# A change to a kernel

A Trainium2 kernel in raw Bass. Each change is traced through the code before it is run; then its result is given, and at the end why.

## The inputs

From the reference program:

~~~python
kernel_name = 'mk_xattn_ffn_d2_seqx_r8_659a2a'
~~~

The reference program's inputs, by name, type and shape:

~~~text
x: float32 [16, 56, 256]
ctx_2048: float32 [16, 1500, 256]
L0_xattn_Wq: float32 [256, 256]
L0_xattn_bq: float32 [256]
L0_xattn_Wkv: float32 [256, 512]
L0_xattn_bkv: float32 [512]
L0_xattn_Wp: float32 [256, 256]
L0_xattn_bp: float32 [256]
L0_ffn_gate_w: float32 [256, 32]
L0_ffn_wg: float32 [32, 256, 96]
L0_ffn_wu: float32 [32, 256, 96]
L0_ffn_wd: float32 [32, 96, 256]
L0_ffn_sg: float32 [256, 192]
L0_ffn_su: float32 [256, 192]
L0_ffn_sd: float32 [192, 256]
L1_xattn_decay: float32 []
L1_xattn_W_in: float32 [256, 256]
L1_xattn_b_in: float32 [256]
L1_xattn_W_out: float32 [256, 256]
L1_xattn_b_out: float32 [256]
L1_xattn_gamma: float32 [256]
L1_xattn_beta: float32 [256]
L1_ffn_router_w: float32 [8, 256]
L1_ffn_w1: float32 [8, 352, 256]
L1_ffn_w2: float32 [8, 256, 176]
~~~

## The kernel

This version passes the check below. Parts that the changes do not touch are left out, as marked.

~~~python
import math
from contextlib import ExitStack
import concourse.bass as bass
from concourse import mybir
BATCH, SEQ, DIM = 16, 56, 256
TOK = BATCH * SEQ
LCTX = 1500
NKEY = BATCH * LCTX
HEADS, HDIM = 16, 16
P = 128
NC = DIM // P
TT = 2 * SEQ
NTT = TOK // TT
HALF = TOK // 2
TPH = HALF // TT
KT = 125
# ... lines 17 to 19 left out
VGEN = 2 * GEN
CT = 24
CK = CT * KT
NCH = NKEY // CK
QB = P
NQB = TOK // QB
SB = 500
NPIECE = CK // SB
# ... lines 28 to 33 stand in the diff
HROWS = PARTS * HDIM
QROWS = HDIM + HROWS
SROWS = 6
MROWS = SROWS + HROWS
ROWS1 = 64
QUAD = 32
# ... lines 40 to 47 left out
BANK = 512
ROUND = 12582912.0
HALFWORD = 8388608.0 + 25600.0
OFFSET = 1024.0
QMAX = 127.0
EPS = 1e-5
LOG255 = math.log(255.0)
TINY = 1e-8
def build(nc, t):
    f32, bf16, f16 = mybir.dt.float32, mybir.dt.bfloat16, mybir.dt.float16
    ALU, ACT, AX = mybir.AluOpType, mybir.ActivationFunctionType, mybir.AxisListType
    pe, act, dve, pool, sp = nc.tensor, nc.scalar, nc.vector, nc.gpsimd, nc.sync
    ctx = ExitStack()
    stages = [ctx]
    def semaphore(name):
        return stages[-1].enter_context(nc.semaphore(name))
    def stage(program):
        with ExitStack() as own:
            stages.append(own)
            program()
            nc.all_engine_barrier()
            stages.pop()
    def two(name):
        return [semaphore(f"{name}{u}") for u in range(2)]
    def sbuf(st, name, shape, dt=f32):
        return st.enter_context(nc.sbuf_tensor(name, shape, dt))
    def psum(st, name, shape, dt=f32):
        return st.enter_context(nc.psum_tensor(name, shape, dt))
# ... lines 76 to 78 left out
    def dve_done(ins):
        ins.then_inc(dve_wrote, 1)
        dve.wait_ge(dve_wrote, 1).then_inc(dve_wrote, -1)
    def pool_done(ins):
        ins.then_inc(pool_wrote, 1)
        pool.wait_ge(pool_wrote, 1).then_inc(pool_wrote, -1)
# ... lines 85 to 87 left out
    NROWS = HEADS * QROWS
    k_rows = scratch("k_rows", (NROWS, NKEY), bf16)
    t_rows = scratch("t_rows", (SROWS, NBATCH, HEADS * TBATCH, KT), bf16)
    q_rows = scratch("q_rows", (NROWS, TOK), bf16)
    q_scale = scratch("q_scale", (TOK, HEADS), f32)
# ... lines 93 to 95 left out
    def token_tiles(x):
        return x.rearrange("(t p) d -> p t d", p=TT)
    def bcast(vec, n):
        return vec.rearrange("(a n) -> a n", a=1).to_broadcast([n, vec.shape[0]])
    def halves_of(w):
        return w.rearrange("(c p) n -> p c n", p=P)
    ident = sbuf(ctx, "ident", [P, P])
    ident_b = sbuf(ctx, "ident_b", [P, P], bf16)
    resid = sbuf(ctx, "resid", [TT, NTT, DIM])
# ... lines 105 to 108 left out
    av = sbuf(ctx, "av", [P, HALF])
    hT = sbuf(ctx, "hT", [P, NC, TOK])
    wp = sbuf(ctx, "wp", [P, NC, DIM])
    unit_max = sbuf(ctx, "unit_max", [QB, NQB, NCH * NPIECE])
# ... lines 113 to 120 stand in the diff
    vr = sbuf(key_st, "vr", [KT, CT, HDIM])
    vt0 = sbuf(key_st, "vt0", [KT, CT, HDIM], f16)
    e_home = sbuf(key_st, "e_home", [P, SLOTS, 2, HALF])
    less = sbuf(key_st, "less", [KT, QUAD], f16)
    sq = sbuf(key_st, "sq", [QB, NQB, HEADS])
    run_max = sbuf(key_st, "run_max", [QB, NQB])
    shift = sbuf(key_st, "shift", [QB, NQB])
    shift_parts = sbuf(key_st, "shift_parts", [QB, NQB, SROWS], bf16)
    decay = sbuf(key_st, "decay", [P, 1])
    vr_ld, vr_free, vt_ready = semaphore("vr_ld"), semaphore("vr_free"), semaphore("vt_ready")
# ... lines 131 to 138 stand in the diff
                               pattern=[[-1, P]], channel_multiplier=1).then_inc(ident_ready, 1)
# ... lines 140 to 146 stand in the diff
            sp.dma_start(resid[:, :, :], token_tiles(t["x"])).then_inc(x_landed, 16)
        pool_program()
        dve_program()
        pe_program()
        sp_program()
    constants()
    class LayerNorm:
# ... lines 154 to 159 left out
        def on_dve(self):
            for i in range(NTT):
                last = dve.bn_stats(self.stats[:, i, :], self.x[:, i, :])
            dve_done(last)
            for i in range(NTT):
                last = dve.bn_aggr(self.mv[:, i, :], self.stats[:, i, :])
            dve_done(last)
            dve.tensor_scalar(self.std[:, :], self.mv[:, :, 1], EPS, None, ALU.add).then_inc(self.var_ready, 1)
            dve.wait_ge(self.std_ready, 1).then_inc(self.std_ready, -1)
            dve_done(dve.reciprocal(self.std[:, :], self.std[:, :]))
            for i in range(NTT):
                last = dve.tensor_scalar(self.h[:, i, :], self.x[:, i, :], self.mv[:, i, 0:1], self.std[:, i:i + 1],
                                         ALU.subtract, ALU.mult)
            return last
        def on_act(self):
            act.wait_ge(self.var_ready, 1).then_inc(self.var_ready, -1)
            act.activation(self.std[:, :], self.std[:, :], ACT.Sqrt).then_inc(self.std_ready, 1)
    def transpose_tokens(h, ps):
        for c in range(NC):
            for i in range(NTT):
# ... lines 180 to 188 stand in the diff
            for c in range(NC):
# ... lines 190 to 295 stand in the diff
    VCOLS = CT * HDIM // 2
    def load_queries(h, y):
        sp.wait_ge(q1_free[y], 1).then_inc(q1_free[y], -1)
        for i in range(PARTS):
            lo = ROWS1 + i * HDIM
            sp.dma_start(q1[y][lo:lo + HDIM, :], q_rows[bass.ds(h * QROWS, HDIM), :]).then_inc(q1_ld[y], 16)
# ... lines 302 to 305 left out
    def load_first(h, j, u):
        sp.wait_ge(k1_free[u], 1).then_inc(k1_free[u], -1)
        sp.dma_start(k1[u][ROWS1:ROWS1 + HROWS, 0:CK],
                     k_rows[bass.ds(h * HROWS + DIM, HROWS), bass.ds(j * CK, CK)]).then_inc(k1_ld[u], 16)
# ... lines 310 to 320 left out
    def load_values(h, j):
        groups = CT // VGEN
# ... lines 323 to 346 left out
    def scaled_values(h, half):
        if half == 0:
            pool.wait_ge(vr_ld, 16).then_inc(vr_ld, -16)
        part = vr[:, half * VTILES:(half + 1) * VTILES, :]
# ... lines 351 to 359 left out
    def keys_and_values():
        st = ExitStack()
        home = e_home[:, :, :, :].rearrange("p s g n -> p (s g n)")
        cx = [home[:, u * NC * GK:(u + 1) * NC * GK].rearrange("p (c n) -> p c n", c=NC) for u in range(3)]
        lo = 3 * NC * GK
        wkv = home[:, lo:lo + NC * 2 * DIM].rearrange("p (c n) -> p c n", c=NC)
        lo += NC * 2 * DIM
        vb = [home[0:KT, lo:lo + VGEN * DIM].rearrange("p (h t d) -> p h t d", h=HEADS, d=HDIM),
# ... lines 368 to 400 stand in the diff
                                   "scales_ready", "home_free"))
        s_full, s_free, t_copied, t_out = (semaphore(n) for n in ("s_full", "s_free", "t_copied", "t_out"))
        wkv_landed, bk_landed, bv_landed, bias_ready = (
            semaphore(n) for n in ("wkv_landed", "bk_landed", "bv_landed", "k_bias_ready"))
        cx_ld, cx_free = ([semaphore(f"{n}{u}") for u in range(3)] for n in ("cx_ld", "cx_free"))
        k_full, k_free, v_full, v_free = (semaphore(n) for n in ("k_full", "k_free", "v_full", "v_free"))
        v_ready, v_kept, v_out, v_seen = semaphore("v_ready"), semaphore("v_kept"), two("v_out"), semaphore("v_seen")
# ... lines 408 to 411 left out
        mid_ready, low_ready = semaphore("mid_ready"), semaphore("low_ready")
# ... lines 413 to 418 stand in the diff
            return parts[n % 4][:, :, 0:DIM].rearrange("p t (h d) -> p t h d", d=HDIM)
        def part(i, n):
            return parts[n % 4][:, :, DIM:].rearrange("p t (h r) -> p t h r", r=HROWS)[:, :, :, i * HDIM:(i + 1) * HDIM]
# ... lines 422 to 433 left out
        class Count:
            def __init__(self):
                self.used = 0
            def next(self):
                self.used += 1
                return self.used % 2
# ... lines 440 to 455 stand in the diff
                    load_ctx(n + 3)
                if n % 2 == 1:
# ... lines 458 to 460 left out
                                 vb[g % 2][:, :, :, :].rearrange("p h t d -> p h (t d)")).then_inc(v_out[g % 2], 16)
# ... lines 462 to 467 stand in the diff
            sp.wait_ge(v_out[1], 16).then_inc(v_out[1], -16)
        def pe_program():
            def project(n, p, piece):
# ... lines 471 to 476 left out
                halves = ((psk[m % 2], 0), (psv[m % 2], DIM))
# ... lines 478 to 484 stand in the diff
                        if i == 1:
# ... lines 486 to 488 left out
            turned = Count()
            def turn(n, lo, piece):
                if in_stage(n) and lo == 0:
                    pe.wait_ge(low_ready, 1).then_inc(low_ready, -1)
                for i in range(lo, lo + 2):
                    if in_stage(n):
                        ps = pst[turned.next()]
                        pe.wait_ge(turn_free, 1).then_inc(turn_free, -1)
# ... lines 497 to 499 left out
                        last.then_inc(rows_full, 1)
                    if i < GEN - 1:
                        piece(2 * lo + 2 + i - lo)
            def turn_scales(batch, piece=None):
                for r in range(PARTS):
# ... lines 505 to 508 left out
                    pe.wait_ge(turn_free, 1).then_inc(turn_free, -1)
                    flat = t_parts[batch % 2][:, r, :, :].rearrange("p h t -> p (h t)")
                    for b in range(TB):
                        last = pe.transpose(ps[:, b, 0:KT], flat[:, b::TB], ident_b[0:KT, 0:KT])
                    last.then_inc(rows_full, 1)
            def pieces(n):
                def piece(b):
                    if not in_stage(n) or b >= NQB:
                        return
                    if b == 0:
                        pe.wait_ge(rows_kept, 1).then_inc(rows_kept, -1)
                    pe.wait_ge(s_free, 1).then_inc(s_free, -1)
                    pe.matmul(first_bank(n, b)[:, 0:GK], q0[:, b * QB:(b + 1) * QB],
# ... lines 522 to 528 stand in the diff
                pe.wait_ge(shift_ready, 1).then_inc(shift_ready, -1)
                for i, lo in enumerate((0, 4)):
                    pe.wait_ge(s_free, 1).then_inc(s_free, -1)
                    for b in range(lo, min(lo + 4, NQB)):
                        last = pe.matmul(ps1[i][0:SROWS, (b - lo) * QB:(b - lo + 1) * QB], shift_parts[:, b, :],
# ... lines 534 to 541 left out
            def spread_tops():
                pe.wait_ge(v_most_ready, 1).then_inc(v_most_ready, -1)
                for c in range(NC):
                    last = pe.matmul(turned_tops[:, c * P:(c + 1) * P], v_wide[:, c, :], ident[:, :], start=True, stop=True)
                last.then_inc(v_all_ready, 1)
# ... lines 547 to 555 stand in the diff
                piece = pieces(n - 1)
# ... lines 557 to 571 left out
            pe.wait_ge(s_free, 4).then_inc(s_free, -4)
            pe.wait_ge(k_free, 2).then_inc(k_free, -2)
            pe.wait_ge(turn_free, 2).then_inc(turn_free, -2)
        def dve_program():
# ... lines 576 to 590 left out
            def maximum(n, b):
# ... lines 592 to 597 left out
                else:
                    dve_done(top)
                    dve.sem_inc(s_free, 1)
                    dve.sem_inc(rows_used, 1)
            def value_top(n, half):
# ... lines 603 to 607 left out
                dve.tensor_reduce(top, vg, axis=AX.X, op=ALU.max, apply_absolute_value=True).then_inc(top_done, 1)
            def value_seen(n, half):
                dve.wait_ge(top_done, 1).then_inc(top_done, -1)
                if n % TOPS == TOPS - 1:
                    cols = slice(half * P, (half + 1) * P)
                    lo, to = ((0, TOPS + 1), (1, 0))[n // TOPS % 2]
                    most = v_amax[:, cols] if n == NGEN - 1 else v_tops[:, to, cols]
                    tops = v_tops[:, lo:lo + TOPS + 1, cols]
                    dve_done(dve.tensor_reduce(most, tops.rearrange("p s c -> p c s"), axis=AX.X, op=ALU.max))
                if half == 1 and n % 2 == 1:
                    dve.sem_inc(v_seen, 1)
# ... lines 619 to 633 stand in the diff
            dve_done(dve.scalar_tensor_tensor(bias[:, :], bias_part[1], ident[0:PARTS, 1:2], bias[:, :],
                                              ALU.mult, ALU.add))
            dve_done(dve.memset(ones[:, :], 1.0))
            dve.scalar_tensor_tensor(bias[:, :], bias_part[2], ident[0:PARTS, 2:3], bias[:, :],
# ... lines 638 to 644 stand in the diff
                dve.sem_inc(q1_free[u], 1)
                dve.sem_inc(q2_free[u], 1)
# ... lines 647 to 652 stand in the diff
                maximum(n - 4, 4 * p + 1)
                dve.wait_ge(k_full, 1).then_inc(k_full, -1)
                dve.tensor_reduce(amax[m % 2][:, :, :], keys_of(m), axis=AX.X, op=ALU.max, apply_absolute_value=True)\
# ... lines 656 to 658 left out
                scale = tiles_of(k_scale, n, 2 * p, 2)
                scale_wait()
                dve.tensor_scalar(scale, amax[m % 2][:, :, :], 1.0 / QMAX, TINY, ALU.mult, ALU.max).then_inc(scale_step, 1)
# ... lines 662 to 666 left out
                dve.reciprocal(inv, scale).then_inc(scale_step, 1)
# ... lines 668 to 698 left out
        def pool_program():
# ... lines 700 to 721 left out
            def low_part(n):
                pool.wait_ge(mid_ready, 1).then_inc(mid_ready, -1)
                pool.tensor_tensor(part(2, n), by_head(rest[n % 2]), part(1, n), ALU.subtract).then_inc(low_ready, 1)
# ... lines 725 to 736 stand in the diff
                    .then_inc(kq_ready, 1)
# ... lines 738 to 757 left out
        def act_program():
# ... lines 759 to 773 left out
            def copy_rows(n, i):
# ... lines 775 to 779 left out
                copied = act.activation(rows[u][:, :, i * KT:(i + 1) * KT], pst[copied_turns.next()][:, :, 0:KT], ACT.Copy)
# ... lines 781 to 788 left out
            def copy_scales(batch):
                if batch > 0:
                    act.wait_ge(t_out, 16 * SROWS).then_inc(t_out, -16 * SROWS)
                for r in range(PARTS):
                    act.wait_ge(rows_full, 1).then_inc(rows_full, -1)
# ... lines 794 to 796 left out
                    act.sem_inc(turn_free, 1)
# ... lines 798 to 801 left out
            def high_part(n):
                act.wait_ge(kq_ready, 1).then_inc(kq_ready, -1)
                act.activation(part(0, n), by_head(kq[n % 2]), ACT.Copy).then_inc(high_ready, 1)
            def mid_part(n):
                act.wait_ge(rest_ready, 1).then_inc(rest_ready, -1)
# ... lines 807 to 816 stand in the diff
                    if batch_of(n - 4) is None:
# ... lines 818 to 826 left out
                if in_stage(n - 1):
# ... lines 828 to 833 stand in the diff
                    copy_rows(n - 3, i)
# ... lines 835 to 840 stand in the diff
                    act.sem_inc(chunk_stored, 1)
# ... lines 842 to 845 left out
            act.wait_ge(rows_used, 2).then_inc(rows_used, -2)
# ... lines 847 to 857 left out
    LAST = (HEADS - 1) % (P // HDIM) * HDIM
    SPREAD = {(NCH - 2, 4): (0, 0), (NCH - 2, 12): (0, 1), (NCH - 1, 4): (1, 0), (NCH - 1, 12): (1, 1)}
    LAG = 5
    QUART = HALF // 2
# ... lines 862 to 869 left out
    def attention():
        st = ExitStack()
# ... lines 872 to 898 left out
        ps1 = [psA[:, i, :] for i in range(4)]
        psp = psA[0:TT, :, :].rearrange("p b (i n) -> p (b i) n", n=DIM)
# ... lines 901 to 905 left out
        e_wrote = semaphore("e_wrote")
        s2_ready, s1_ready, s1_free = (semaphore(n) for n in ("s2_ready", "s1_ready", "s1_free"))
        pair_ready = semaphore("pair_ready")
        z_landed, raw_landed, raw_free, wp_landed, wp_last_landed, bp_landed = (
            semaphore(n) for n in ("z_landed", "raw_landed", "raw_free", "wp_landed", "wp_last_landed", "bp_landed"))
        z_ready, z_spread, scales_turned, wp_ready, wp_scaled, heads_ready = (
            semaphore(n) for n in ("z_ready", "z_spread", "scales_turned", "wp_ready", "wp_scaled", "heads_ready"))
        fold_ready, z_folded, av_folded, last_ready = (
            semaphore(n) for n in ("fold_ready", "z_folded", "av_folded", "last_ready"))
# ... lines 915 to 922 left out
        class Turn:
            def __init__(self):
                self.used, self.banks = 0, 4
            def next(self):
                self.used += 1
                return ps1[self.used % self.banks]
# ... lines 929 to 949 left out
        def sp_program():
# ... lines 951 to 972 left out
            def load_sums_half(c):
                rows = P if c == 0 else LAST
# ... lines 975 to 1029 left out
        def pe_program():
# ... lines 1031 to 1049 left out
            def score_pair(i, u, y):
                rows = slice(ROWS1, ROWS1 + MROWS)
# ... lines 1052 to 1055 left out
            def piece(n, y):
# ... lines 1057 to 1059 left out
                rows = slice(ROWS1, ROWS1 + HROWS)
# ... lines 1061 to 1112 left out
            def sum_values(u, half):
                pe.wait_ge(vt_ready, 1).then_inc(vt_ready, -1)
                flat = vt[u][:, :, :].rearrange("p t d -> p (t d)")
# ... lines 1116 to 1125 left out
            def spread_z(c, g):
                rows = P if c == 0 else LAST
# ... lines 1128 to 1133 left out
            def project(tiles):
                for i in tiles:
# ... lines 1136 to 1138 left out
                    for c in range(NC):
                        rows = P if c == 0 else LAST
                        pe.matmul(psp[:, i, :], hT[0:rows, c, i * TT:(i + 1) * TT], wp[0:rows, c, :],
                                  start=False, stop=False, skip_group_check=True)
            def project_last():
# ... lines 1144 to 1154 left out
                for i in range(NTT):
                    rows = slice(i // TPH * QUAD, i // TPH * QUAD + HDIM)
# ... lines 1157 to 1537 left out
        def on_pe(self, hT, used=None):
# ... lines 1539 to 1592 left out
        def on_act(self):
            ffn = self.ffn
            for h, x, n, g in self.halves():
                act.wait_ge(self.gate_full, 1).then_inc(self.gate_full, -1)
                act.activation(ffn.gate[0:n, :], ffn.ps_gate[0:n, 0:HALF], ACT.Silu).then_inc(self.gate_ready, 1)
                if h == 0:
                    act.wait_ge(self.comb_turned, 1).then_inc(self.comb_turned, -1)
                    act.activation(self.combT[:, :], ffn.ps_turn[0:self.rows, 0:TOK], ACT.Copy)\
                       .then_inc(self.comb_ready, 1)
        def on_dve(self):
            ffn = self.ffn
            for h, x, n, g in self.halves():
                dve.wait_ge(self.gate_ready, 1).then_inc(self.gate_ready, -1)
                dve.wait_ge(self.w_full, 1).then_inc(self.w_full, -1)
                dve_done(dve.tensor_tensor(ffn.weighted[h % 2][0:n, :], ffn.ps_w[0:n, 0:HALF], ffn.gate[0:n, :], ALU.mult))
                dve.sem_inc(self.w_read, 1)
                if h >= 2:
                    dve.wait_ge(self.dn_done, 1).then_inc(self.dn_done, -1)
                dve.wait_ge(self.up_full, 1).then_inc(self.up_full, -1)
                dve.tensor_tensor(ffn.hid[h % 2][0:n, :], ffn.ps_up[0:n, 0:HALF], ffn.weighted[h % 2][0:n, :], ALU.mult)\
                   .then_inc(self.hid_ready, 1)
            dve.wait_ge(self.dn_done, 2).then_inc(self.dn_done, -2)
            dve_done(dve.tensor_tensor(resid[:, :, :], resid[:, :, :], ffn.ps_down, ALU.add))
# ... lines 1616 to 1629 left out
        def on_dve(vals, mask):
            for i in range(NTT):
                last = dve.max(top[:, i, :], vals[:, i, :])
            dve_done(last)
            for i in range(NTT):
                last = dve.match_replace(out=marked[:, i, :], in_to_replace=top[:, i, :], in_values=vals[:, i, :],
                                         imm_value=-3.0e38)
            dve_done(last)
            dve_done(dve.tensor_tensor(mask[:, :, :], marked[:, :, pad:], vals[:, :, pad:], ALU.not_equal))
# ... lines 1639 to 1650 left out
        psp = psb[0:TT, :, :].rearrange("p b (i n) -> p (b i) n", n=DIM)
        psr = psb[0:TT, 3, :].rearrange("p (i n) -> p i n", n=BANK // NTT)
        norm = LayerNorm(st, resid, h, "0")
        top, choose = top_mask(st, "0", N_EXP0, PAD0)
        gw_landed = semaphore("gw_landed")
        h_ready, h_turned, hT_ready, gated = (semaphore(n) for n in ("h0_ready", "h0_turned", "hT0_ready", "gated0"))
        pad_ready, score_ready = semaphore("pad_ready"), semaphore("score_ready")
        def sp_program():
            sp.dma_start(gw[:, :, :], halves_of(t["L0_ffn_gate_w"])).then_inc(gw_landed, 16)
            experts.on_sp(t["gu0"], t["dn0"])
        def pool_program():
            experts.on_pool()
        def pe_program():
            pe.wait_ge(h_ready, 1).then_inc(h_ready, -1)
            transpose_tokens(h, ps).then_inc(h_turned, 1)
            pe.wait_ge(gw_landed, 16).then_inc(gw_landed, -16)
            pe.wait_ge(hT_ready, 1).then_inc(hT_ready, -1)
            project_tokens(hT, gw, psr, N_EXP0).then_inc(gated, 1)
            experts.on_pe(hT, used)
        def act_program():
            norm.on_act()
            act.wait_ge(pad_ready, 1).then_inc(pad_ready, -1)
            act.wait_ge(gated, 1).then_inc(gated, -1)
            act.activation(score[:, :, PAD0:], psr[:, :, 0:N_EXP0], ACT.Sigmoid).then_inc(score_ready, 1)
            experts.on_act()
# ... lines 1676 to 1706 left out
        psp = psb[0:TT, :, :].rearrange("p b (i n) -> p (b i) n", n=DIM)
        psr = psb[0:TT, 3, :].rearrange("p (i n) -> p i n", n=BANK // NTT)
# ... lines 1709 to 1713 left out
        h_ready, h_turned, hT_ready, routed = (semaphore(n) for n in ("h1_ready", "h1_turned", "hT1_ready", "routed"))
        diff_ready, exp_ready = semaphore("diff_ready"), semaphore("exp_ready")
        def sp_program():
            sp.dma_start(rw[:, :, :], halves_of(t["router_wT"])).then_inc(rw_landed, 16)
            sp.dma_start(gamma[:, :], bcast(t["L1_xattn_gamma"], TT)).then_inc(gb_landed, 16)
            sp.dma_start(beta[:, :], bcast(t["L1_xattn_beta"], TT)).then_inc(gb_landed, 16)
            experts.on_sp(t["gu1"], t["dn1"], used)
# ... lines 1721 to 1727 left out
        def pe_program():
            pe.wait_ge(sel_ready, 1).then_inc(sel_ready, -1)
            for i in range(NTT):
                last = pe.matmul(psp[:, i, :], sel[:, i * TT:(i + 1) * TT], summary[:, :], start=True, stop=True)
            last.then_inc(summed, 1)
            pe.wait_ge(h_ready, 1).then_inc(h_ready, -1)
            transpose_tokens(h, ps).then_inc(h_turned, 1)
            pe.wait_ge(rw_landed, 16).then_inc(rw_landed, -16)
            pe.wait_ge(hT_ready, 1).then_inc(hT_ready, -1)
            project_tokens(hT, rw, psr, N_EXP1).then_inc(routed, 1)
            experts.on_pe(hT)
        def act_program():
            norm_z.on_act()
            norm_y.on_act()
            norm_1.on_act()
            act.wait_ge(diff_ready, 1).then_inc(diff_ready, -1)
            act.activation(diff[:, :, :], diff[:, :, :], ACT.Exp).then_inc(exp_ready, 1)
            experts.on_act()
# ... lines 1746 to 1777 left out
        st = ExitStack()
        h = sbuf(st, "h0", [TT, NTT, DIM])
        ps, psb = psum(st, "ps_a", [P, 4, BANK]), psA
# ... lines 1781 to 1783 left out
        first, second = Experts(st, "0", N_ALL0, F0, ffn), Experts(st, "1", N_EXP1, F1, ffn)
# ... lines 1785 to 1832 left out
~~~

## The check

Each version is built for the chip and then run in the instruction-level simulator with its race detector on. The run must end, and the outputs must be finite and agree with the reference within bounds. A version can fail by a data race, a semaphore race, a deadlock, NaN or inf, wrong values, a read of memory that it has not written, or a refusal by the build. The simulator fills memory that was never written with NaN and refuses most reads of bytes that still belong to an earlier tile.

## Change 1, to the kernel above

~~~diff
--- before.py
+++ after.py
@@ -28,6 +28,7 @@
 SLOTS = 8
 TBATCH = 48
 STORED = 30
+QTURNS = (8, 9, 10, 12)
 TOPS = 4
 NBATCH = NKEY // (KT * TBATCH)
 PARTS = 3
@@ -113,8 +114,10 @@
     key_st = ExitStack()
     k_scale = sbuf(key_st, "k_scale", [KT, HEADS, NKEY // KT])
     k_inv = sbuf(key_st, "k_inv", [KT, NKEY // KT, HEADS])
-    k1 = [sbuf(key_st, f"k1_{u}", [ROWS1 + MROWS, CK + P - KT], bf16) for u in range(2)]
-    k2 = [sbuf(key_st, f"k2_{u}", [MROWS, CK + P - KT], bf16) for u in range(2)]
+    KHOME = 3008
+    k_home = sbuf(key_st, "k_home", [P, 4 * KHOME], bf16)
+    k1 = [k_home[0:ROWS1 + MROWS, u * KHOME:u * KHOME + CK + P - KT] for u in range(2)]
+    k2 = [k_home[0:MROWS, (2 + u) * KHOME:(2 + u) * KHOME + CK + P - KT] for u in range(2)]
     q1 = [sbuf(key_st, f"q1_{u}", [ROWS1 + MROWS, TOK], bf16) for u in range(2)]
     q2 = [sbuf(key_st, f"q2_{u}", [MROWS, TOK], bf16) for u in range(2)]
     sk = [sbuf(key_st, f"sk{u}", [KT, CT]) for u in range(2)]
@@ -131,8 +134,9 @@
     k1_ld, k1_free, k2_ld, k2_free, sk_ld, q1_ld, q1_free, q2_ld, q2_free = (
         two(n) for n in ("k1_ld", "k1_free", "k2_ld", "k2_free", "sk_ld", "q1_ld", "q1_free", "q2_ld", "q2_free"))
     shift_ready, shift_turned, q2_ready = (semaphore(n) for n in ("shift_ready", "shift_turned", "q2_ready"))
+    x_landed = semaphore("x_landed")
     def constants():
-        ident_ready, ident_b_ready, x_landed = semaphore("ident_ready"), semaphore("ident_b_ready"), semaphore("x_landed")
+        ident_ready, ident_b_ready = semaphore("ident_ready"), semaphore("ident_b_ready")
         def pool_program():
             pool_done(pool.memset(ident[:, :], 0.0))
             pool.affine_select(out=ident[:, :], in_=ident[:, :], compare_op=ALU.not_equal, fill=1.0, base=0,
@@ -140,7 +144,6 @@
         def dve_program():
             dve.wait_ge(ident_ready, 1).then_inc(ident_ready, -1)
             dve.tensor_copy(ident_b[:, :], ident[:, :]).then_inc(ident_b_ready, 1)
-            dve.wait_ge(x_landed, 16).then_inc(x_landed, -16)
         def pe_program():
             pe.wait_ge(ident_b_ready, 1).then_inc(ident_b_ready, -1)
         def sp_program():
@@ -180,9 +183,10 @@
                 last = pe.transpose(ps[:, 2 * c + i // TPH, (i % TPH) * TT:(i % TPH + 1) * TT],
                                     h[:, i, c * P:(c + 1) * P], ident[0:TT, 0:TT])
         return last
-    def copy_transposed(hT, ps):
+    def copy_transposed(hT, ps, on_act=False):
         for c in range(NC):
-            last = dve.tensor_copy(hT[:, c, :].rearrange("p (b n) -> p b n", b=2), ps[:, 2 * c:2 * c + 2, 0:HALF])
+            to, what = hT[:, c, :].rearrange("p (b n) -> p b n", b=2), ps[:, 2 * c:2 * c + 2, 0:HALF]
+            last = act.activation(to, what, ACT.Copy) if on_act else dve.tensor_copy(to, what)
         return last
     def project_tokens(hT, w, ps, width=DIM):
         for i in range(NTT):
@@ -190,106 +194,6 @@
                 last = pe.matmul(ps[:, i, 0:width], hT[:, c, i * TT:(i + 1) * TT], w[:, c, 0:width],
                                  start=(c == 0), stop=(c == NC - 1))
         return last
-    def queries():
-        st = ExitStack()
-        h = sbuf(st, "h", [TT, NTT, DIM])
-        wq = sbuf(st, "wq", [P, NC, DIM])
-        bq = sbuf(st, "bq", [TT, DIM])
-        q = sbuf(st, "q", [TT, NTT, DIM])
-        rest = sbuf(st, "q_rest", [TT, NTT, DIM])
-        amax = sbuf(st, "q_amax", [TT, NTT * HEADS])
-        scale = sbuf(st, "q_scale_sb", [TT, NTT * HEADS])
-        parts = sbuf(st, "q_parts", [TT, NTT, HEADS, QROWS], bf16)
-        rows = sbuf(st, "q_rows_sb", [P, NROWS // P, TOK], bf16)
-        ps = psum(st, "ps_q", [P, 4, BANK])
-        psp = ps[0:TT, :, :].rearrange("p b (i n) -> p (b i) n", n=DIM)
-        psr = [psum(st, f"ps_qrows{i}", [P, 2 * BANK], bf16) for i in range(4)]
-        wq_landed, bq_landed, q_stored = semaphore("wq_landed"), semaphore("bq_landed"), semaphore("q_stored")
-        h_ready, h_turned, hT_ready, q_ready = (
-            semaphore(n) for n in ("hq_ready", "hq_turned", "hTq_ready", "q_ready"))
-        parts_ready, pair_turned, pair_copied = (semaphore(n) for n in ("q_parts_ready", "q_turned", "q_copied"))
-        rows_ready, scale_ready = semaphore("q_rows_ready"), semaphore("q_scale_ready")
-        norm = LayerNorm(st, resid, h, "q")
-        NPAIR = NROWS // P
-        def sp_program():
-            sp.dma_start(wq[:, :, :], halves_of(t["L0_xattn_Wq"])).then_inc(wq_landed, 16)
-            sp.dma_start(bq[:, :], bcast(t["L0_xattn_bq"], TT)).then_inc(bq_landed, 16)
-            sp.wait_ge(scale_ready, 1).then_inc(scale_ready, -1)
-            sp.dma_start(token_tiles(q_scale), scale[:, :].rearrange("p (t h) -> p t h", h=HEADS))\
-              .then_inc(q_stored, 16)
-            sp.wait_ge(rows_ready, 1).then_inc(rows_ready, -1)
-            sp.dma_start(q_rows.rearrange("(b r) n -> r b n", r=P), rows[:, :, :]).then_inc(q_stored, 16)
-            sp.wait_ge(q_stored, 32).then_inc(q_stored, -32)
-        def act_program():
-            norm.on_act()
-        def pe_program():
-            pe.wait_ge(h_ready, 1).then_inc(h_ready, -1)
-            transpose_tokens(h, ps).then_inc(h_turned, 1)
-            pe.wait_ge(wq_landed, 16).then_inc(wq_landed, -16)
-            pe.wait_ge(hT_ready, 1).then_inc(hT_ready, -1)
-            project_tokens(hT, wq, psp).then_inc(q_ready, 1)
-            pe.wait_ge(parts_ready, 1).then_inc(parts_ready, -1)
-            flat = parts[:, :, :, :].rearrange("p t h r -> p t (h r)")
-            for b in range(NPAIR):
-                if b >= 4:
-                    pe.wait_ge(pair_copied, 1).then_inc(pair_copied, -1)
-                for i in range(NTT):
-                    last = pe.transpose(psr[b % 4][:, i * TT:(i + 1) * TT], flat[:, i, b * P:(b + 1) * P],
-                                        ident_b[0:TT, 0:TT])
-                last.then_inc(pair_turned, 1)
-            pe.wait_ge(pair_copied, 3).then_inc(pair_copied, -3)
-        def dve_program():
-            norm.on_dve().then_inc(h_ready, 1)
-            dve.wait_ge(h_turned, 1).then_inc(h_turned, -1)
-            copy_transposed(hT, ps).then_inc(hT_ready, 1)
-            dve.wait_ge(bq_landed, 16).then_inc(bq_landed, -16)
-            dve.wait_ge(q_ready, 1).then_inc(q_ready, -1)
-            dve_done(dve.tensor_tensor(q[:, :, :], psp, bq[:, :].rearrange("p (o n) -> p o n", o=1)
-                                       .to_broadcast([TT, NTT, DIM]), ALU.add))
-            flat = q[:, :, :].rearrange("p t n -> p (t n)")
-            groups = NTT * HEADS
-            xg = flat.rearrange("p (g d) -> p g d", d=HDIM)
-            def per_group(x):
-                return x[:, :].rearrange("p (g o) -> p g o", o=1).to_broadcast([TT, groups, HDIM])
-            dve_done(dve.tensor_scalar(flat, flat, 1.0 / math.sqrt(HDIM), None, ALU.mult))
-            dve_done(dve.tensor_reduce(amax[:, :], xg, axis=AX.X, op=ALU.max, apply_absolute_value=True))
-            dve_done(dve.tensor_scalar(scale[:, :], amax[:, :], 1.0 / QMAX, TINY, ALU.mult, ALU.max))
-            dve.sem_inc(scale_ready, 1)
-            dve_done(dve.reciprocal(amax[:, :], scale[:, :]))
-            dve_done(dve.tensor_tensor(xg, xg, per_group(amax), ALU.mult))
-            dve_done(dve.tensor_scalar(flat, flat, ROUND, ROUND, ALU.add, ALU.subtract))
-            qh = q[:, :, :].rearrange("p t (h d) -> p t h d", d=HDIM)
-            rh = rest[:, :, :].rearrange("p t (h d) -> p t h d", d=HDIM)
-            def part(i):
-                return parts[:, :, :, i * HDIM:(i + 1) * HDIM]
-            for i in range(NTT):
-                last = dve.tensor_copy(part(0)[:, i], qh[:, i])
-            dve_done(last)
-            dve_done(dve.tensor_tensor(xg, xg, per_group(scale), ALU.mult))
-            for i in range(NTT):
-                last = dve.tensor_copy(part(1)[:, i], qh[:, i])
-            dve_done(last)
-            for i in range(NTT):
-                last = dve.tensor_tensor(rh[:, i], qh[:, i], part(1)[:, i], ALU.subtract)
-            dve_done(last)
-            for i in range(NTT):
-                last = dve.tensor_copy(part(2)[:, i], rh[:, i])
-            dve_done(last)
-            for i in range(NTT):
-                last = dve.tensor_tensor(part(3)[:, i], rh[:, i], part(2)[:, i], ALU.subtract)
-            last.then_inc(parts_ready, 1)
-            for b in range(NPAIR):
-                dve.wait_ge(pair_turned, 1).then_inc(pair_turned, -1)
-                copied = dve.tensor_copy(rows[:, b, :], psr[b % 4][:, 0:TOK])
-                if b < NPAIR - 1:
-                    copied.then_inc(pair_copied, 1)
-            copied.then_inc(rows_ready, 1)
-        sp_program()
-        act_program()
-        pe_program()
-        dve_program()
-        st.close()
-    stage(queries)
     ctxT = t["ctxT"].rearrange("(c p) n -> p c n", p=P)
     NBLK = NROWS // P
     VTILES = CT // 2
@@ -368,33 +272,60 @@
               sbuf(st, "vb1", [KT, HEADS, VGEN, HDIM])]
         lo += VGEN * DIM
         kq = [home[0:KT, lo:lo + GEN * DIM].rearrange("p (t d) -> p t d", d=DIM), sbuf(st, "kq1", [KT, GEN, DIM])]
-        bk = sbuf(st, "bk", [PARTS, DIM])
         bv = sbuf(st, "bv", [KT, DIM])
-        bias = sbuf(st, "k_bias", [PARTS, DIM], bf16)
+        bk = kq[1][0:PARTS, 0:2, :].rearrange("p t n -> p (t n)")
+        bias = sbuf(st, "k_bias", [PARTS, 2 * DIM], bf16)
         ones = sbuf(st, "k_ones", [PARTS, KT], bf16)
         rest = [sbuf(st, f"krest{u}", [KT, GEN, DIM]) for u in range(2)]
         scaled = [sbuf(st, f"k_scaled{u}", [KT, 2, DIM]) for u in range(2)]
         amax = [sbuf(st, f"k_amax{u}", [KT, 2, HEADS]) for u in range(2)]
         parts = [sbuf(st, f"kparts{u}", [KT, GEN, NROWS], bf16) for u in range(4)]
-        bias_rest = rest[0][0:PARTS, 0, :]
-        bias_part = [parts[0][0:PARTS, i, 0:DIM] for i in range(PARTS)]
+        bias_rest = rest[0][0:PARTS, 0:2, :].rearrange("p t n -> p (t n)")
+        bias_part = [parts[0][0:PARTS, i, 0:2 * DIM] for i in range(PARTS)]
         rows = [sbuf(st, f"krows{u}", [P, NBLK, GK], bf16) for u in range(2)]
         warm = sbuf(st, "warm", [1, 1])
         v_tops = sbuf(st, "v_tops", [KT, TOPS + 2, DIM])
         q0 = sbuf(st, "q0", [HROWS, TOK], bf16)
-        t_parts = [sbuf(st, f"t_parts{u}", [KT, PARTS, HEADS, TBATCH], bf16) for u in range(2)]
+        TB = HEADS * TBATCH // P
+        PT = PARTS * HEADS * TBATCH
+        t_home = sbuf(st, "t_home", [P, PT + PARTS * TB * KT], bf16)
+        t_parts = [x.rearrange("p (r h t) -> p r h t", r=PARTS, h=HEADS) for x in (
+            sbuf(st, "t_parts0", [KT, PT], bf16)[:, :], t_home[0:KT, 0:PT])]
+        t_rows_sb = t_home[:, PT:].rearrange("p (r b k) -> p r b k", r=PARTS, k=KT)
         t_rest = sbuf(st, "t_rest", [KT, GEN, HEADS])
-        TB = HEADS * TBATCH // P
-        t_rows_sb = sbuf(st, "t_rows_sb", [P, PARTS, TB, KT], bf16)
+        GROUPS = NTT * HEADS
+        q = t_home[0:TT, 0:2 * NTT * DIM].bitcast(f32)
+        h = q.rearrange("p (t n) -> p t n", n=DIM)
+        kh = k_home
+        q_parts = kh[0:TT, 0:NTT * NROWS]
+        lo = NTT * NROWS
+        q_rows_sb = [kh[:, lo + u * TOK:lo + (u + 1) * TOK] for u in range(2)]
+        lo += 2 * TOK
+        wq = kh[:, lo:lo + 2 * NC * DIM].bitcast(f32).rearrange("p (c n) -> p c n", c=NC)
+        lo += 2 * NC * DIM
+        q_amax, q_sc = (kh[0:TT, lo + i * 2 * GROUPS:lo + (i + 1) * 2 * GROUPS].bitcast(f32) for i in range(2))
+        q0_in = sbuf(st, "q0_in", [TT, NTT, PARTS, HDIM], bf16)
+        norm = LayerNorm(st, resid, h, "q")
         ps_k = [psum(st, f"ps_k{i}", [P, BANK]) for i in range(2)]
         ps_v = [psum(st, f"ps_v{i}", [P, BANK]) for i in range(2)]
         psk, psv = ([x[0:KT, :].rearrange("p (t n) -> p t n", n=DIM) for x in banks] for banks in (ps_k, ps_v))
         tops_turned, turned_tops = ps_v[0][:, 0:NC * KT].rearrange("p (c k) -> p c k", k=KT), ps_v[1][0:KT, 0:DIM]
         v_most = sbuf(st, "v_most", [P, NC])
-        v_wide = sbuf(st, "v_wide", [P, NC, KT])
-        pst = [psum(st, f"ps_krows{i}", [P, NBLK, P], bf16) for i in range(2)]
-        ps1 = [psum(st, f"ps_first{i}", [QB, BANK]) for i in range(2)]
-        q0_landed, rows_kept, rows_used = (semaphore(n) for n in ("q0_landed", "rows_kept", "rows_used"))
+        v_wide = hT[:, :, 0:KT]
+        ps_q = psum(st, "ps_q", [P, 4, BANK])
+        pst = [ps_q[:, i, :].bitcast(bf16).rearrange("p (b k) -> p b k", k=P) for i in range(2)]
+        ps1 = [ps_q[:, 2 + i, :] for i in range(2)]
+        q0_turned = ps1[0].bitcast(bf16)[0:HROWS, 0:TOK]
+        psp = ps_q[0:TT, :, :].rearrange("p b (i n) -> p (b i) n", n=DIM)
+        wq_landed, h_ready, h_turned, hT_ready, q_ready, q_kept, sc_ready, sc_stored = (
+            semaphore(n) for n in ("wq_landed", "hq_ready", "hq_turned", "hTq_ready", "q_ready", "q_kept",
+                                   "q_sc_ready", "q_sc_stored"))
+        q_stored = two("q_stored")
+        ints_ready, qv_ready, qh_ready, qr_ready, qm_ready, ql_ready, q0_ready, q0_in_ready, q0_made = (
+            semaphore(n) for n in ("q_ints_ready", "q_values_ready", "q_high_ready", "q_rest_ready", "q_mid_ready",
+                                   "q_low_ready", "q0_ready", "q0_in_ready", "q0_made"))
+        q_copied = semaphore("q_copied")
+        rows_kept, rows_used = semaphore("rows_kept"), semaphore("rows_used")
         chunk_stored, sq_landed, decay_landed = (semaphore(n) for n in ("chunk_stored", "sq_landed", "decay_landed"))
         v_amax_ready, v_turned, v_most_ready, v_all_ready, v_inv_ready, scales_ready, home_free = (
             semaphore(n) for n in ("v_amax_ready", "v_turned", "v_most_ready", "v_all_ready", "v_inv_ready",
@@ -413,6 +344,12 @@
         parts_free, rows_full, turn_free, rows_copied = (
             semaphore(n) for n in ("parts_free", "rows_full", "turn_free", "rows_copied"))
         rows_out = two("rows_out")
+        def q_part(i):
+            return q_parts.rearrange("p (g r) -> p g r", r=QROWS)[:, :, i * HDIM:(i + 1) * HDIM]
+        def q_groups():
+            return q.rearrange("p (g d) -> p g d", d=HDIM)
+        def per_group(x):
+            return x.rearrange("p (g o) -> p g o", o=1).to_broadcast([TT, GROUPS, HDIM])
         def by_head(x):
             return x[:, :, :].rearrange("p t (h d) -> p t h d", d=HDIM)
         def ints(n):
@@ -440,16 +377,15 @@
         def sp_program():
             def load_ctx(n):
                 sp.dma_start(cx[n % 3][:, :, :], ctxT[:, :, n * GK:(n + 1) * GK]).then_inc(cx_ld[n % 3], 16)
+            sp.dma_start(bk[:, 0:DIM], bcast(t["L0_xattn_bkv"][0:DIM], PARTS)).then_inc(bk_landed, 16)
+            sp.dma_start(bk[:, DIM:], bcast(t["L0_xattn_bq"], PARTS)).then_inc(bk_landed, 16)
             sp.dma_start(wkv[:, :, :], halves_of(t["L0_xattn_Wkv"])).then_inc(wkv_landed, 16)
             load_ctx(0)
-            sp.dma_start(bk[:, :], bcast(t["L0_xattn_bkv"][0:DIM], PARTS)).then_inc(bk_landed, 16)
+            sp.dma_start(wq, halves_of(t["L0_xattn_Wq"])).then_inc(wq_landed, 16)
             sp.dma_start(bv[:, :], bcast(t["L0_xattn_bkv"][DIM:2 * DIM], KT)).then_inc(bv_landed, 16)
             load_ctx(1)
             load_ctx(2)
-            for i in range(PARTS):
-                sp.dma_start(q0[i * HDIM:(i + 1) * HDIM, :], q_rows[0:HDIM, :]).then_inc(q0_landed, 16)
             sp.dma_start(decay[:, :], bcast(t["L1_xattn_decay"], P)).then_inc(decay_landed, 16)
-            sp.dma_start(sq[:, :, :], q_scale.rearrange("(b p) h -> p b h", p=QB)).then_inc(sq_landed, 16)
             for n in range(NGEN):
                 sp.wait_ge(cx_free[n % 3], 1).then_inc(cx_free[n % 3], -1)
                 if n + 3 < NGEN:
@@ -462,6 +398,12 @@
                     if g == NGEN // 2 - 1:
                         sp.wait_ge(v_out[1 - g % 2], 16).then_inc(v_out[1 - g % 2], -16)
                         sp.sem_inc(home_free, 1)
+                if n == 5:
+                    sp.wait_ge(sc_ready, 1).then_inc(sc_ready, -1)
+                    sp.dma_start(token_tiles(q_scale), q_sc.rearrange("p (t h) -> p t h", h=HEADS)).then_inc(sc_stored, 16)
+                if n == 8:
+                    sp.wait_ge(sc_stored, 16).then_inc(sc_stored, -16)
+                    sp.dma_start(sq[:, :, :], q_scale.rearrange("(b p) h -> p b h", p=QB)).then_inc(sq_landed, 16)
                 if n == STORED + 1:
                     sp.wait_ge(chunk_stored, 1).then_inc(chunk_stored, -1)
                     load_first_chunk()
@@ -478,7 +420,7 @@
                 for i in range(2):
                     if in_stage(n):
                         tile = slice((2 * p + i) * KT, (2 * p + i + 1) * KT)
-                        pe.matmul(psk[m % 2][:, i, :], ones[:, :], bias[:, :], start=True, stop=False)
+                        pe.matmul(psk[m % 2][:, i, :], ones[:, :], bias[:, 0:DIM], start=True, stop=False)
                         for c in range(NC):
                             last = [pe.matmul(ps[:, i, :], cx[u][:, c, tile], wkv[:, c, lo:lo + DIM],
                                               start=(c == 0 and lo > 0), stop=(c == NC - 1)) for ps, lo in halves]
@@ -522,7 +464,31 @@
                               rows[n % 2][0:HROWS, DIM // P, :], start=True, stop=True, tile_position=(0, 0))\
                       .then_inc(s_full, 1)
                 return piece
-            pe.wait_ge(q0_landed, 48).then_inc(q0_landed, -48)
+            def project_queries():
+                pe.wait_ge(wq_landed, 16).then_inc(wq_landed, -16)
+                pe.wait_ge(hT_ready, 1).then_inc(hT_ready, -1)
+                for i in range(NTT):
+                    pe.matmul(psp[:, i, :], ones[:, 0:TT], bias[:, DIM:], start=True, stop=False)
+                    for c in range(NC):
+                        last = pe.matmul(psp[:, i, :], hT[:, c, i * TT:(i + 1) * TT], wq[:, c, :], start=False,
+                                         stop=(c == NC - 1))
+                last.then_inc(q_ready, 1)
+            def turn_first_queries():
+                pe.wait_ge(s_free, 1).then_inc(s_free, -1)
+                pe.wait_ge(q0_in_ready, 1).then_inc(q0_in_ready, -1)
+                for i in range(NTT):
+                    last = pe.transpose(q0_turned[:, i * TT:(i + 1) * TT],
+                                        q0_in[:, i, :, :].rearrange("p r d -> p (r d)"), ident_b[0:TT, 0:TT])
+                last.then_inc(q0_made, 1)
+            def turn_queries(b):
+                if b == 0:
+                    pe.wait_ge(ql_ready, 1).then_inc(ql_ready, -1)
+                ps = pst[turned.next()].rearrange("p b k -> p (b k)")
+                pe.wait_ge(turn_free, 1).then_inc(turn_free, -1)
+                for i in range(NTT):
+                    last = pe.transpose(ps[:, i * TT:(i + 1) * TT], q_parts[:, i * NROWS + b * P:i * NROWS + (b + 1) * P],
+                                        ident_b[0:TT, 0:TT])
+                last.then_inc(rows_full, 1)
             pe.wait_ge(bias_ready, 1).then_inc(bias_ready, -1)
             pe.wait_ge(wkv_landed, 16).then_inc(wkv_landed, -16)
             def shift_rows():
@@ -547,9 +513,21 @@
             no_piece = pieces(-1)
             for n in range(NGEN):
                 piece = pieces(n - 4)
+                if n == 4:
+                    pe.wait_ge(q0_ready, 1).then_inc(q0_ready, -1)
                 for p in range(2):
                     project(n, p, piece)
                     turn(n - 3, 2 * p, piece)
+                    if (n, p) == (0, 1):
+                        pe.wait_ge(h_ready, 1).then_inc(h_ready, -1)
+                        transpose_tokens(h, ps_q).then_inc(h_turned, 1)
+                    if (n, p) == (1, 0):
+                        project_queries()
+                    if (n, p) == (3, 0):
+                        turn_first_queries()
+                if n in QTURNS:
+                    for b in range(2):
+                        turn_queries(QTURNS.index(n) * 2 + b)
                 if in_stage(n - 3) and batch_of(n - 3) is not None:
                     turn_scales(batch_of(n - 3))
             for n in range(NGEN - 3, NGEN):
@@ -619,15 +597,29 @@
             def largest_values():
                 dve.wait_ge(v_turned, 1).then_inc(v_turned, -1)
                 dve_done(dve.tensor_reduce(v_most[:, :], tops_turned, axis=AX.X, op=ALU.max))
-                dve.tensor_copy(v_wide[:, :, :], v_most[:, :].rearrange("p (c o) -> p c o", o=1).to_broadcast([P, NC, KT]))\
+                dve.tensor_copy(v_wide, v_most[:, :].rearrange("p (c o) -> p c o", o=1).to_broadcast([P, NC, KT]))\
                    .then_inc(v_most_ready, 1)
             def value_scales():
                 dve.wait_ge(v_all_ready, 1).then_inc(v_all_ready, -1)
                 dve_done(dve.tensor_scalar(v_scale[:, :], turned_tops, 1.0 / QMAX, TINY, ALU.mult, ALU.max))
                 dve.reciprocal(v_inv[:, :], v_scale[:, :]).then_inc(v_inv_ready, 1)
-            dve.wait_ge(bk_landed, 16).then_inc(bk_landed, -16)
-            dve_done(dve.tensor_copy(bias_part[0], bk[:, :]))
-            dve_done(dve.tensor_tensor(bias_rest, bk[:, :], bias_part[0], ALU.subtract))
+            def query_scales():
+                dve.wait_ge(q_kept, 1).then_inc(q_kept, -1)
+                dve.sem_inc(s_free, 2)
+                dve_done(dve.tensor_reduce(q_amax, q_groups(), axis=AX.X, op=ALU.max, apply_absolute_value=True))
+                dve_done(dve.tensor_scalar(q_sc, q_amax, 1.0 / QMAX, TINY, ALU.mult, ALU.max))
+                dve.sem_inc(sc_ready, 1)
+                dve_done(dve.reciprocal(q_amax, q_sc))
+            def query_ints():
+                dve_done(dve.tensor_tensor(q_groups(), q_groups(), per_group(q_amax), ALU.mult))
+                dve_done(dve.tensor_scalar(q_part(0), q_groups(), ROUND, ROUND, ALU.add, ALU.subtract))
+                dve.sem_inc(ints_ready, 1)
+                first = q_parts.rearrange("p (t x) -> p t x", t=NTT)[:, :, 0:HDIM]
+                dve.tensor_copy(q0_in[:, :, :, :], first.rearrange("p t (o d) -> p t o d", o=1)
+                                .to_broadcast([TT, NTT, PARTS, HDIM])).then_inc(q0_in_ready, 1)
+            dve.wait_ge(bk_landed, 32).then_inc(bk_landed, -32)
+            dve_done(dve.tensor_copy(bias_part[0], bk))
+            dve_done(dve.tensor_tensor(bias_rest, bk, bias_part[0], ALU.subtract))
             dve_done(dve.tensor_copy(bias_part[1], bias_rest))
             dve_done(dve.tensor_tensor(bias_part[2], bias_rest, bias_part[1], ALU.subtract))
             dve_done(dve.tensor_scalar(bias[:, :], bias_part[0], ident[0:PARTS, 0:1], None, ALU.mult))
@@ -638,7 +630,8 @@
                                      ALU.mult, ALU.add).then_inc(bias_ready, 1)
             dve_done(dve.memset(v_tops[:, 0, :], 0.0))
             dve.sem_inc(k_free, 2)
-            dve.sem_inc(s_free, 2)
+            dve.wait_ge(x_landed, 16).then_inc(x_landed, -16)
+            norm.on_dve().then_inc(h_ready, 1)
             for u in range(2):
                 dve.sem_inc(k1_free[u], 1)
                 dve.sem_inc(k2_free[u], 1)
@@ -647,6 +640,15 @@
             dve.sem_inc(vr_free, 1)
             for m in range(2 * NGEN):
                 n, p = divmod(m, 2)
+                if m == 4:
+                    query_scales()
+                if m == 5:
+                    query_ints()
+                if m == 7:
+                    dve.wait_ge(q0_made, 1).then_inc(q0_made, -1)
+                    dve_done(dve.tensor_copy(q0[:, :], q0_turned))
+                    dve.sem_inc(s_free, 1)
+                    dve.sem_inc(q0_ready, 1)
                 maximum(n - 4, 4 * p)
                 if m > 0:
                     scaled_keys(m - 1)
@@ -725,12 +727,22 @@
             pool.memset(less[:, 0:QUAD - 3], 0.0)
             pool.memset(less[:, QUAD - 2:], 0.0)
             pool.memset(less[:, QUAD - 3:QUAD - 2], -1.0)
-            for u in range(2):
-                pool_done(pool.memset(k2[u][:, CK:], 0.0))
-                pool_done(pool.memset(k1[u][ROWS1:, CK:], 0.0))
             pool.wait_ge(bv_landed, 16).then_inc(bv_landed, -16)
             for n in range(NGEN):
                 q4, r4 = by_head(kq[n % 2]), by_head(rest[n % 2])
+                if n == 2:
+                    pool.wait_ge(ints_ready, 1).then_inc(ints_ready, -1)
+                    pool.tensor_tensor(q_groups(), q_part(0), per_group(q_sc), ALU.mult).then_inc(qv_ready, 1)
+                if n == 4:
+                    pool.wait_ge(qh_ready, 1).then_inc(qh_ready, -1)
+                    pool.tensor_tensor(q_groups(), q_groups(), q_part(1), ALU.subtract).then_inc(qr_ready, 1)
+                if n == 6:
+                    pool.wait_ge(qm_ready, 1).then_inc(qm_ready, -1)
+                    pool.tensor_tensor(q_part(3), q_groups(), q_part(2), ALU.subtract).then_inc(ql_ready, 1)
+                if n == STORED - 4:
+                    for u in range(2):
+                        pool_done(pool.memset(k2[u][:, CK:], 0.0))
+                        pool_done(pool.memset(k1[u][ROWS1:, CK:], 0.0))
                 add_bias(n)
                 pool.wait_ge(kr_ready, 1).then_inc(kr_ready, -1)
                 pool.tensor_tensor(q4, ints(n), per_head(tiles_of(k_scale, n, 0, GEN), GEN), ALU.mult)\
@@ -807,10 +819,35 @@
                 act.activation(part(1, n), by_head(rest[n % 2]), ACT.Copy).then_inc(mid_ready, 1)
             v_copied = semaphore("v_copied")
             copied_turns = Count()
+            def keep_queries():
+                act.wait_ge(q_ready, 1).then_inc(q_ready, -1)
+                for b in range(4):
+                    kept = act.activation(h[:, 2 * b:2 * b + 2, :], psp[:, 2 * b:2 * b + 2, :], ACT.Copy,
+                                          scale=1.0 / math.sqrt(HDIM))
+                kept.then_inc(v_copied, 1)
+                act.wait_ge(v_copied, 1).then_inc(v_copied, -1)
+                act.sem_inc(q_kept, 1)
+                act.sem_inc(turn_free, 2)
+            def copy_queries(b):
+                u = b % 2
+                if b >= 2:
+                    act.wait_ge(q_stored[u], 16).then_inc(q_stored[u], -16)
+                act.wait_ge(rows_full, 1).then_inc(rows_full, -1)
+                act.activation(q_rows_sb[u], pst[copied_turns.next()].rearrange("p b k -> p (b k)")[:, 0:TOK], ACT.Copy)\
+                   .then_inc(q_copied, 1)
+                act.wait_ge(q_copied, 1).then_inc(q_copied, -1)
+                act.sem_inc(turn_free, 1)
+                act.dma_start(q_rows[b * P:(b + 1) * P, :], q_rows_sb[u]).then_inc(q_stored[u], 16)
             act.sem_inc(v_free, 2)
-            act.sem_inc(turn_free, 2)
             act.sem_inc(parts_free, 4)
+            norm.on_act()
             for n in range(NGEN + 4):
+                if n == 5:
+                    act.wait_ge(qv_ready, 1).then_inc(qv_ready, -1)
+                    act.activation(q_part(1), q_groups(), ACT.Copy).then_inc(qh_ready, 1)
+                if n == 6:
+                    act.wait_ge(qr_ready, 1).then_inc(qr_ready, -1)
+                    act.activation(q_part(2), q_groups(), ACT.Copy).then_inc(qm_ready, 1)
                 if in_stage(n - 2) and n - 2 < NGEN - 1:
                     mid_part(n - 2)
                 if in_stage(n - 4):
@@ -828,6 +865,8 @@
                     high_part(n - 1)
                 if n - 2 == NGEN - 1:
                     mid_part(n - 2)
+                if n == 1:
+                    keep_queries()
                 if in_stage(n):
                     keep_values(n, 1)
                 for i in range(2, 4) if in_stage(n - 3) else ():
@@ -835,6 +874,15 @@
                 if in_stage(n - 3) and batch_of(n - 3) is not None:
                     store_rows(n - 3)
                     copy_scales(batch_of(n - 3))
+                if n == 0:
+                    act.wait_ge(h_turned, 1).then_inc(h_turned, -1)
+                    copy_transposed(hT, ps_q, on_act=True).then_inc(hT_ready, 1)
+                if n in QTURNS:
+                    for b in range(2):
+                        copy_queries(QTURNS.index(n) * 2 + b)
+                if n == QTURNS[-1] + 2:
+                    for u in range(2):
+                        act.wait_ge(q_stored[u], 16).then_inc(q_stored[u], -16)
                 if in_stage(n):
                     values_kept(n, 1)
                 if n == STORED:
~~~

### Trace

1. Hunks in order.
- `QTURNS` is added.
- `k1`/`k2` become slices of one `k_home`.
- `x_landed` moves out of `constants` and its wait goes.
- `copy_transposed` gains an ACT form.
- The `queries` stage goes.
- In `keys_and_values`: `bk` lies in `kq[1]`, `bias` is 512 wide, and `t_parts[1]`, `t_rows_sb` and `q`/`h` share `t_home`. `q_parts`, `q_rows_sb`, `wq`, `q_amax`, `q_sc` lie in `k_home`. `v_wide` lies in `hT`. `pst` and `ps1` become banks of `ps_q`.
- SP loads `wq` and bq, and stores and reloads the scales at n=5 and n=8.
- PE, DVE, Pool and ACT get query work at chosen generations. The tail memsets move to Pool n=26.

2. Extents in `k_home`: HROWS=48, QROWS=64, NROWS=1024, NTT=8, TOK=896. `q_parts` takes 0..8192, `q_rows_sb` 8192..9984, `wq` 9984..11008, `q_amax` and `q_sc` 11008..11520, against 4*3008=12032. fp32 views start at even bf16 columns. In `t_home`, PT=2304 and TB=6 give 2304+2250=4554, and `q` takes 4096. All fit.

3. Space and banks. New SBUF is `q0_in` (768 B), 512 B of bias, 40 B of `k_home` and the small LayerNorm tiles. Gone are `bk` (1024 B) and `v_wide` (1000 B), so growth is about nil. PSUM is ps_k 2, ps_v 2, ps_q 4: eight banks.

4. Removed `x_landed` wait: who orders `resid`? DVE now has `dve.wait_ge(x_landed, 16)` directly before `norm.on_dve()`, and the semaphore outlives `constants`. DVE is the only reader in this stage.

5. Bias. Two DMAs fill `bk`, and `bk_landed` waits for 32, the total of both. `bias_part[i]` is `parts[0][0:3, i, 0:512]` with i<4. Pool's first write of `kq[1]` is generation 1, behind `kr_ready`, which DVE raises after its bias work. PE projects keys with `bias[:, 0:DIM]` and queries with `bias[:, DIM:]`. Columns agree.

6. First trips on `ps_q`. PE (0,1) waits `h_ready`, transposes into all four banks, raises `h_turned`. ACT at the end of iteration 0 copies to hT, raises `hT_ready`. PE (1,0) projects into `psp`, raises `q_ready`. ACT `keep_queries` at n=1 copies out, then `turn_free` rises by 2 and DVE raises `s_free` by 2 after `q_kept`. The first `turn` is at n=3, the first `piece` at n=4. Neither can enter a bank early. Two `psp` slices share a bank, and the second `start=True` clears bits, but the first group has ended by then, which the Trainium skill's PSUM page makes harmless.

7. Could `keep_queries` consume a `v_copied` increment of `keep_values`? `keep_values(n, 1)` comes after it. Where `values_kept(n, 0)` stands, and whether either uses `v_copied`, is in lines left out. No printed line shows an overlap.

8. `h`/`q` alias: ACT overwrites `h` at n=1 after `q_ready`, which PE raises after its transposes of `h`. DVE reads `q` after `q_kept`. `query_ints` writes `q_part(0)`, then `ints_ready`; Pool n=2 overwrites q with ints times `q_sc`. DVE's later `q0_in` copy reads only `q_parts`, which Pool does not write there. ACT n=5 writes part 1, Pool n=4 subtracts after `qh_ready`, ACT n=6 part 2, Pool n=6 part 3. A chain of single increments, each with one wait.

9. Does that chain deadlock? Pool n=2 waits for DVE m=5. DVE m=4 would need to avoid Pool's `add_bias(2)`; the calls of `value_top` are left out, so this stays unproved, but no printed wait closes a cycle. Pool n=4 waits for the start of ACT 5. ACT 4 has `high_part(3)`, fed by Pool 3's `kq`, whose `kr_ready` comes from `quantised(7)` at DVE m=8. That needs PE n=4 pieces, and PE n=4 needs `q0_ready` from m=7. Pool 4 is in none of these. Pool n=6 waits for ACT 6, and ACT 5 needs of Pool nothing later than Pool 4's `kq`.

10. Query 0. PE (3,0) takes one `s_free` of two, waits `q0_in_ready` (m=5), and transposes [112,48] eight times into 1792 bytes of bank 2. Before that, `turn(0, 0)` needs `low_part(0)`. Were it in Pool iteration 3 after the `kr_ready` wait, `quantised(7)` at m=8 would sit behind m=7's `q0_made`. But the old pipeline's PE (n,0) turn of n-3 would then have needed `quantised(2n+1)`, whose `k_full` comes from PE (n,1), a cycle in code that runs. So it is in iteration 2 or earlier, needing at most m=6. DVE m=7 copies `q0`, returns `s_free`, raises `q0_ready`. Rows i*16+d hold head 0's integers three times, as the removed loads gave. The `s_free` balance is unchanged for the final drain.

11. Turn counters. PE turns rows 0..3 of n-3, then two query blocks at n=8,9,10,12. ACT copies rows 0..3, then the same two blocks. Scale turns come after generations 11, 23, 35, 47 (48 tiles over 4), so at n=14 first; they never share an iteration with `QTURNS`, and the parity of `Count` agrees. `ql_ready` is raised at Pool n=6.

12. Stores. `QTURNS.index(n) * 2 + b` runs 0..7. Each `q_stored[u]` gets four completions of 16, with waits at b=2,4,6 (or 3,5,7) and one at n=14. One DMA per semaphore is in flight. ACT waits `q_copied` before the DMA. `q_scale`: store at SP n=5 after `sc_ready` (m=4), completion awaited at n=8 before `sq` is read back. The DVE wait on `sq_landed` is in left-out lines.

13. Reuse of `k_home`: PE's last read is n=12, DMAs have ended by ACT n=14, and the memsets are at Pool n=26, behind `kr_ready`, hence behind `k_full` of PE's later projects. The ACT side is carried by the high-part and mid-part handshakes. `load_first_chunk` at SP n=31 follows ACT's `chunk_stored` at n=30 and touches 0:CK, not the tails. `t_parts[1]` starts at generation 12 and `t_rows_sb` at n=14, after Pool's n=6 read of q. `v_wide` is written at the end, long after PE's n=1 reads of hT.

14. Operands: Pool reads only SBUF (`q_parts`, `q`, `q_sc`). ACT and DVE read PSUM and write SBUF. The bf16 transposes have even counts of 112. ROUND add and subtract run in fp32 before the bf16 cast of integers up to 127, which is exact. The 1/sqrt factor is applied after the bias, as before.

15. Weighing: no fault is found in printed lines. Residual risk is in `v_copied` and in the unseen place of `value_top`. The riskiest new access is the later reuse of the `q_parts` and `q_rows_sb` bytes, closed by ACT's `q_stored` waits at `QTURNS[-1] + 2` and by `chunk_stored`. The forecast is a pass.

Verdict before the run: it passes the check (chance of passing: 77 in 100).

### Result

The version passed the check. It also gave the right result on a Trainium2 chip.

## Why change 1 passed

A near version failed with a semaphore race:

~~~text
SemaphoreRace: Activation (I-7664) waits for semaphore $138 q_stored >= 16, which can be met by Activation (I-7629) (incremented it to 16) and also by Activation (I-7634) (incremented it to 32): on hardware the wait may pass after either.
~~~

From that version to this one:

~~~diff
--- before.py
+++ after.py
@@ -318,7 +318,8 @@
         q0_turned = ps1[0].bitcast(bf16)[0:HROWS, 0:TOK]
         psp = ps_q[0:TT, :, :].rearrange("p b (i n) -> p (b i) n", n=DIM)
-        wq_landed, h_ready, h_turned, hT_ready, q_ready, q_kept, q_stored, sc_ready, sc_stored = (
-            semaphore(n) for n in ("wq_landed", "hq_ready", "hq_turned", "hTq_ready", "q_ready", "q_kept", "q_stored",
+        wq_landed, h_ready, h_turned, hT_ready, q_ready, q_kept, sc_ready, sc_stored = (
+            semaphore(n) for n in ("wq_landed", "hq_ready", "hq_turned", "hTq_ready", "q_ready", "q_kept",
                                    "q_sc_ready", "q_sc_stored"))
+        q_stored = two("q_stored")
         ints_ready, qv_ready, qh_ready, qr_ready, qm_ready, ql_ready, q0_ready, q0_in_ready, q0_made = (
             semaphore(n) for n in ("q_ints_ready", "q_values_ready", "q_high_ready", "q_rest_ready", "q_mid_ready",
@@ -831,5 +832,5 @@
                 u = b % 2
                 if b >= 2:
-                    act.wait_ge(q_stored, 16).then_inc(q_stored, -16)
+                    act.wait_ge(q_stored[u], 16).then_inc(q_stored[u], -16)
                 act.wait_ge(rows_full, 1).then_inc(rows_full, -1)
                 act.activation(q_rows_sb[u], pst[copied_turns.next()].rearrange("p b k -> p (b k)")[:, 0:TOK], ACT.Copy)\
@@ -837,5 +838,5 @@
                 act.wait_ge(q_copied, 1).then_inc(q_copied, -1)
                 act.sem_inc(turn_free, 1)
-                act.dma_start(q_rows[b * P:(b + 1) * P, :], q_rows_sb[u]).then_inc(q_stored, 16)
+                act.dma_start(q_rows[b * P:(b + 1) * P, :], q_rows_sb[u]).then_inc(q_stored[u], 16)
             act.sem_inc(v_free, 2)
             act.sem_inc(parts_free, 4)
@@ -881,5 +882,6 @@
                         copy_queries(QTURNS.index(n) * 2 + b)
                 if n == QTURNS[-1] + 2:
-                    act.wait_ge(q_stored, 32).then_inc(q_stored, -32)
+                    for u in range(2):
+                        act.wait_ge(q_stored[u], 16).then_inc(q_stored[u], -16)
                 if in_stage(n):
                     values_kept(n, 1)
~~~

The riskiest spot is `copy_queries(b)`. It reuses `q_rows_sb[b % 2]` while earlier stores to `q_rows` may still be reading it. Stores `b` and `b+1` can be in flight together, so the wait for 16 at `b >= 2` must stand for store `b-2` alone.

`q_stored = two("q_stored")` makes it so. Each half gets its +16 only from its own buffer's store, and `act.wait_ge(q_stored[u], 16).then_inc(q_stored[u], -16)` precedes the next write of that buffer. Four stores per half meet three waits in the loop and one at `n == QTURNS[-1] + 2`.

The near version used one `q_stored`. Its message says a wait for 16 can be met by I-7629 (to 16) and by I-7634 (to 32). These are likely the stores of `b = 0` and `b = 1`, with I-7664 the wait of `b = 2`.

The rule comes from the message and from the Trainium skill's DMA page. DMA completions need not come in issue order, and increments of two DMAs in flight can together fill one count, so where a wait must stand for one of several DMAs in flight whose completions are not ordered, each slot in flight needs its own semaphore. Without it, ACT could overwrite a buffer whose store had not finished. The near version was not run on a chip. This version was right on one.

The trace in hindsight. The forecast was right. Step 12 decided it: "One DMA per semaphore is in flight", with three waits per half in the loop and one at n=14 for four stores. Step 7 left `v_copied` open and step 9 left the place of `value_top` "unproved". Step 12 left the `sq_landed` wait to unprinted lines, and step 10 placed `low_part(0)` by inference from the running pipeline. The simulator run settles for this program that none of these gives a deadlock or a reported race. The chip run shows a right result once, not the absence of a race.

To carry over. When stores rotate over two buffers and the wait before reuse counts one store, check that each buffer has its own completion semaphore, since two DMAs in flight on one semaphore, with completions that are not ordered, let that wait pass on either.
